# A change to a kernel

A Trainium2 kernel in Tile for eight cores. Each change is traced through the code before it is run; then its result is given, and at the end why.

## The inputs

From the reference program:

~~~python
kernel_name = 'mk_xattn_ffn_d1_seqx_r8_fc8fdf'
~~~

The reference program's inputs, by name, type and shape, before any split over the cores:

~~~text
x: bfloat16 [16, 64, 256]
ctx_2048: bfloat16 [16, 64, 256]
L0_xattn_w_in: bfloat16 [192, 64]
L0_xattn_b_in: bfloat16 [192]
L0_xattn_w_out: bfloat16 [64, 64]
L0_xattn_b_out: bfloat16 [64]
L0_xattn_w_ct: bfloat16 [64, 64]
L0_xattn_b_ct: bfloat16 [64]
L0_ffn_gate_w: bfloat16 [8, 256]
L0_ffn_w1: bfloat16 [8, 128, 256]
L0_ffn_w2: bfloat16 [8, 256, 128]
L0_ffn_w3: bfloat16 [8, 128, 256]
L0_ffn_ws1: bfloat16 [128, 256]
L0_ffn_ws2: bfloat16 [256, 128]
L0_ffn_ws3: bfloat16 [128, 256]
~~~

## The kernel

This version passes the check below.

~~~python
from concourse import mybir
from concourse.masks import make_identity
F32 = mybir.dt.float32
BF16 = mybir.dt.bfloat16
U32 = mybir.dt.uint32
ALU = mybir.AluOpType
ACTF = mybir.ActivationFunctionType
AX = mybir.AxisListType
ET = mybir.EngineType
LIMIT = 64.0 / 8.0**0.5
def input_shard_spec():
    b = (("core_a", "core_b", "hbm"), None, None)
    return {"x": b, "ctx_2048": b}
def kernel(tc, ins, outs):
    nc = tc.nc
    ins = {k: v[tuple(slice(None) for _ in v.shape)] for k, v in ins.items()}
    out = outs[0][:, :, :]
    with (
        tc.sbuf_pool(name="sb", bufs=1) as sb,
        tc.psum_pool(name="ps", bufs=1) as ps,
        tc.manual_schedule(engines={ET.PE, ET.DVE, ET.Activation, ET.Pool, ET.SP}),
    ):
        _body(tc, nc, ins, out, sb, ps)
def _body(tc, nc, ins, out, sb, ps):
    x = ins["x"].rearrange("b e t -> (b e) t")
    ctx = ins["ctx_2048"].rearrange("b e t -> (b e) t")
    w_in, b_in = ins["L0_xattn_w_in"], ins["L0_xattn_b_in"]
    w_out, b_out = ins["L0_xattn_w_out"], ins["L0_xattn_b_out"]
    w_ct, b_ct = ins["L0_xattn_w_ct"], ins["L0_xattn_b_ct"]
    gate_w = ins["L0_ffn_gate_w"]
    w1, w2, w3 = ins["L0_ffn_w1"], ins["L0_ffn_w2"], ins["L0_ffn_w3"]
    ws1, ws2, ws3 = ins["L0_ffn_ws1"], ins["L0_ffn_ws2"], ins["L0_ffn_ws3"]
    V, S, G, T, Y = nc.vector, nc.scalar, nc.gpsimd, nc.tensor, nc.sync
    def st(shape, dt, name):
        return sb.tile(shape, dt, name=name, tag=name)
    def pS(name, dt=F32):
        return ps.tile([128, 2, 512 if dt == F32 else 1024], dt, name=name, tag="S", bufs=3)
    def pO(c, name, dt=F32):
        return ps.tile([128, 512 if dt == F32 else 1024], dt, name=name, tag=f"o{c}", bufs=1)
    x_sb = st([128, 256], BF16, "x_sb")
    wq = st([128, 2, 64], BF16, "wq")
    wv = st([128, 2, 64], BF16, "wv")
    brow = st([128, 5, 2, 64], BF16, "brow")
    bd4s = st([128, 544], BF16, "bd4s")
    bd4 = bd4s[:, 0:512].rearrange("p (j f) -> p j f", j=4)
    def diag(t, u):
        return t[:].rearrange("p (j f) -> p j f", f=136)[:, :, 64 * u : 64 * u + 64].rearrange(
            "p j (h r) -> p j h r", r=32)[:, :, :, 0:8]
    bd = st([128, 5, 128], BF16, "bd")
    bc = st([128, 3, 1], BF16, "bc")
    bv = bc[:, 2, :]
    gw = st([8, 256], BF16, "gw")
    ctx_sb = st([128, 256], BF16, "ctx_sb")
    w1T = st([128, 2, 1152], BF16, "w1T")
    w3T = st([128, 2, 1152], BF16, "w3T")
    w2T = st([128, 1, 2304], BF16, "w2T")
    S.dma_start(out=wv[0:64, :, :], in_=w_in[128:192, :].unsqueeze(1).to_broadcast([64, 2, 64]))
    S.dma_start(out=wv[64:128, :, :], in_=w_out.unsqueeze(1).to_broadcast([64, 2, 64]))
    S.preload_act_table_set("natural_log_exp_and_others")
    Y.dma_start(out=x_sb[:], in_=x)
    Y.dma_start(out=wq[:], in_=w_in[0:128, :].unsqueeze(1).to_broadcast([128, 2, 64]))
    ones = st([128, 256], BF16, "ones")
    V.memset(ones[:], 1.0)
    V.memset(bd4s[:], 0.0)
    for d in range(2):
        Y.dma_start(out=bc[64 * d : 64 * d + 64, :, :], in_=b_in.rearrange("(a e o) -> e a o", a=3, o=1))
    ident = st([128, 128], BF16, "ident")
    make_identity(nc, ident[:])
    def brow_dma(a, na, src):
        Y.dma_start(out=brow[0:1, a : a + na, :, :],
                    in_=src.rearrange("(o a u e) -> o a u e", o=1, a=na, u=1).to_broadcast([1, na, 2, 64]))
    V.memset(bd[:], 0.0)
    eps = st([128, 1], F32, "eps")
    V.memset(eps[:], 1e-5)
    brow_dma(3, 1, b_out)
    Y.dma_start(out=gw[:], in_=gate_w)
    Y.dma_start(out=ctx_sb[:], in_=ctx)
    for d in range(2):
        Y.dma_start(out=bd[64 * d : 64 * d + 64, 4, 64 * d : 64 * d + 64], in_=w_ct)
    brow_dma(4, 1, b_ct)
    Y.dma_start_transpose(out=w1T[:, :, 0:128], in_=ws1)
    Y.dma_start_transpose(out=w3T[:, :, 0:128], in_=ws3)
    Y.dma_start_transpose(out=w1T[:, :, 128:1152], in_=w1.rearrange("e i d -> (e i) d"))
    Y.dma_start_transpose(out=w3T[:, :, 128:1152], in_=w3.rearrange("e i d -> (e i) d"))
    Y.dma_start_transpose(out=w2T[:, :, 0:256], in_=ws2)
    Y.dma_start_transpose(out=w2T[:, :, 256:2304], in_=w2.rearrange("e d i -> (e d) i"))
    mside = st([128, 64], BF16, "mside")
    mmain = st([128, 128], BF16, "mmain")
    vp = st([128, 2, 4, 4, 32], BF16, "vp")
    vs = st([128, 2, 4, 4, 32], BF16, "vs")
    onesp = st([128, 4, 32], BF16, "onesp")
    oness = st([128, 2, 4, 32], BF16, "oness")
    jmask = st([128, 4], F32, "jmask")
    bqm = st([128, 4], F32, "bqm")
    V.tensor_reduce(out=jmask[:], in_=ident[:].rearrange("p (g j d) -> p j g d", g=4, j=4), axis=AX.XY, op=ALU.add)
    G.tensor_tensor(out=bqm[:], in0=jmask[:], in1=bc[:, 0, :].to_broadcast([128, 4]), op=ALU.mult)
    G.affine_select(out=mmain[:], in_=ones[:, 0:128], pattern=[[1, 128]], compare_op=ALU.is_ge,
                    fill=0.0, base=64, channel_multiplier=-1)
    G.affine_select(out=mmain[:], in_=mmain[:], pattern=[[-1, 128]], compare_op=ALU.is_ge,
                    fill=0.0, base=64, channel_multiplier=1)
    G.affine_select(out=mside[0:64, :], in_=ones[0:64, 0:64], pattern=[[1, 64]], compare_op=ALU.is_ge,
                    fill=0.0, base=0, channel_multiplier=-1)
    G.affine_select(out=mside[64:128, :], in_=ones[64:128, 0:64], pattern=[[-1, 64]], compare_op=ALU.is_ge,
                    fill=0.0, base=0, channel_multiplier=1)
    G.memset(vs[:], 0.0)
    iota8 = st([128, 8], F32, "iota8")
    G.iota(iota8[:], pattern=[[1, 8]], base=0, channel_multiplier=0, allow_small_or_imprecise_dtypes=True)
    V.memset(onesp[:], 0.0)
    V.memset(oness[:], 0.0)
    for j in range(4):
        V.memset(onesp[:, j, 8 * j : 8 * j + 8], 1.0)
    for a in range(2):
        V.tensor_copy(out=oness[64 * a : 64 * a + 64, a], in_=onesp[64 * a : 64 * a + 64])
    stats1 = st([128, 6], F32, "stats1")
    mv1 = st([128, 2], F32, "mv1")
    stats2 = st([128, 2, 6], F32, "stats2")
    mv2 = st([128, 2], F32, "mv2")
    def ln_rstd(mv, n):
        lv = st([128, 1], F32, "lv" + n)
        rstd = st([128, 1], F32, "rstd" + n)
        S.activation(out=lv[:], in_=mv[:, 1:2], func=ACTF.Ln, bias=eps[:])
        S.activation(out=rstd[:], in_=lv[:], func=ACTF.Exp, scale=-0.5)
        return rstd
    def ln_apply(src, dst, mv, rstd):
        V.tensor_scalar(out=dst, in0=src, scalar1=mv[:, 0:1], scalar2=rstd[:], op0=ALU.subtract, op1=ALU.mult)
    dup = lambda t: t[:].rearrange("p a e -> p (a e)")
    warm = pS("warm")
    def dummy(t, k, n=128):
        for _ in range(k):
            T.matmul(t[:, 0, 0:n], ones[:, 0:128], ones[:, 0:n], start=True, stop=True)
    tp = pO(1, "tp", BF16)
    dummy(warm, 10, 256)
    tp2 = pO(0, "tp2", BF16)
    T.transpose(tp[:, 0:128], dup(wq), ident[:])
    T.transpose(tp2[:, 0:128], dup(wv), ident[:])
    dummy(warm, 3, 256)
    V.bn_stats(out=stats1[:], in_=x_sb[:])
    V.bn_aggr(out=mv1[:], in_=stats1[:])
    tq = tp[:, 0:128].rearrange("p (a e) -> p a e", a=2)
    tq2 = tp2[:, 0:128].rearrange("p (a e) -> p a e", a=2)
    rstd1 = ln_rstd(mv1, "1")
    hb = [slice(0, 64), slice(64, 128)]
    for d in range(2):
        V.tensor_copy(out=bd[hb[d], 0:2, hb[d]], in_=tq[hb[d]])
    for d in range(2):
        S.copy(out=bd[hb[d], 2:4, hb[d]], in_=tq2[hb[d]])
    xn = st([128, 256], BF16, "xn")
    ln_apply(x_sb[:], xn[:], mv1, rstd1)
    for d in range(2):
        V.tensor_copy(out=diag(bd4s, d)[hb[d]], in_=tq[hb[d], 0, :].rearrange("p (h j d) -> p j h d", h=2, j=4))
    b2 = brow[:].rearrange("p a b e -> p a (b e)")
    kq = pO(1, "kq")
    qo = [pS(f"qx{j}")[:, 0, 0:256] for j in range(3)] + [pO(0, "qx3")[:, 0:256]]
    T.matmul(kq[:, 0:256], bd[:, 1, :], xn[:], start=True, stop=True)
    for j in range(4):
        T.matmul(qo[j], bd4[:, j, :], xn[:], start=True, stop=True)
    V.memset(vp[:], 0.0)
    kT = st([128, 256], BF16, "kT")
    qm = st([128, 4, 256], BF16, "qm")
    gwT = st([128, 2, 2, 8], BF16, "gwT")
    V.tensor_copy(out=kT[:], in_=kq[:, 0:256])
    def q_act(j):
        S.activation(out=qm[:, j, :], in_=qo[j], func=ACTF.Identity, bias=bqm[:, j : j + 1])
    def q_dve(j):
        V.tensor_scalar_add(out=qm[:, j, :], in0=qo[j], scalar1=bqm[:, j : j + 1])
    q_act(0)
    q_dve(1)
    q_act(2)
    q_dve(3)
    SC = 1.0 / (8.0 ** 0.5)
    lnD = st([128, 256], F32, "lnD")
    rD = st([128, 256], F32, "rD")
    on = st([128, 256], BF16, "on")
    yT = st([128, 256], BF16, "yT")
    x2 = st([128, 256], F32, "x2")
    nb = st([128, 1], F32, "nb")
    bcol = st([128, 1], F32, "bcol")
    bctx = st([128, 256], BF16, "bctx")
    x2p = {}
    def x2_0(c):
        cs = slice(128 * c, 128 * c + 128)
        T.matmul(x2p[c], b2[0:1, 4, :], ones[0:1, 0:128], start=True, stop=False, skip_group_check=True)
        T.matmul(x2p[c], ident[:], x_sb[:, cs], start=False, stop=False, skip_group_check=True)
        T.matmul(x2p[c], bd[:, 4, :], bctx[:, cs], start=False, stop=False, skip_group_check=True)
    def x2_1(c):
        cs = slice(128 * c, 128 * c + 128)
        T.matmul(x2p[c], bd[:, 4, :], yT[:, cs], start=False, stop=True, skip_group_check=True)
    babs = st([128, 1], F32, "babs")
    def attention(n):
        od = {}
        started = set()
        def od_of(c):
            if c not in od:
                od[c] = pO(c, f"od{c}{n}")
            return od[c][:, 0:256].rearrange("p (a q) -> p a q", a=2)
        def pv_mm(c, g, dst, lhs, rhs, qs, last):
            first = (c, g) not in started
            started.add((c, g))
            T.matmul(od_of(c)[32 * g : 32 * g + 32, dst, qs], lhs, rhs, start=first, stop=last, skip_group_check=True)
        def s_mm(out, r, j, ks, qs):
            T.matmul(out, kT[r, ks], qm[r, j, qs], start=True, stop=True)
        def s_main(c, jp):
            ss = [pS(f"s{c}{jp}{pr}{n}") for pr in range(2)]
            cs = slice(128 * c, 128 * c + 128)
            for jj in range(2):
                for g in range(4):
                    s_mm(ss[g // 2][:, g % 2, 128 * jj : 128 * jj + 128], slice(32 * g, 32 * g + 32), 2 * jp + jj, cs, cs)
            return ss
        def s_side():
            ss = [pS(f"ss{pr}{n}") for pr in range(2)]
            for j in range(4):
                for g in range(4):
                    r = slice(32 * g, 32 * g + 32)
                    o_ = ss[g // 2][:, g % 2, 64 * j : 64 * j + 64]
                    s_mm(o_[0:64], r, j, slice(128, 192), slice(64, 128))
                    s_mm(o_[64:128], r, j, slice(64, 128), slice(128, 192))
            return ss
        def e(ss, mask, w, nm_):
            pms = []
            for pr in range(2):
                src = ss[pr][:, :, 0:256]
                p0 = st([128, 2, 256], BF16, f"p0{nm_}{pr}")
                pm = st([128, 2, 256], BF16, f"pm{nm_}{pr}")
                S.activation(out=p0[:], in_=src, func=ACTF.Exp, scale=SC)
                V.tensor_tensor(out=pm[:].rearrange("p g (j f) -> p (g j) f", f=w),
                                in0=p0[:].rearrange("p g (j f) -> p (g j) f", f=w),
                                in1=mask[:].unsqueeze(1).to_broadcast([128, 512 // w, w]), op=ALU.mult)
                pms.append(pm)
            return pms
        def v_main(pms, c, jp):
            for jj in range(2):
                j = 2 * jp + jj
                for dst in (1, 0):
                    for g in range(4):
                        pv_mm(c, g, dst, vp[:, c, g, j, :] if dst == 0 else onesp[:, j, :],
                              pms[g // 2][:, g % 2, 128 * jj : 128 * jj + 128], slice(0, 128),
                              j == 3 and dst == 0)
        def v_side(pms, a):
                for j in range(4):
                    for dst in (1, 0):
                        for g in range(4):
                            pv_mm(a, g, dst, vs[:, a, g, j, :] if dst == 0 else oness[:, a, j, :],
                                  pms[g // 2][:, g % 2, 64 * j : 64 * j + 64], slice(64 - 64 * a, 128 - 64 * a),
                                  False)
        def norm_a(c):
            cs = slice(128 * c, 128 * c + 128)
            S.activation(out=lnD[:, cs], in_=od_of(c)[:, 1], func=ACTF.Ln)
            S.activation(out=rD[:, cs], in_=lnD[:, cs], func=ACTF.Exp, scale=-1.0)
        def norm_b(c):
            cs = slice(128 * c, 128 * c + 128)
            V.tensor_tensor(out=on[:, cs], in0=od_of(c)[:, 0], in1=rD[:, cs], op=ALU.mult)
        po = {}
        def proj_a(c):
            cs = slice(128 * c, 128 * c + 128)
            T.matmul(po[c][:, 0, 0:128], bd[:, 3, :], on[:, cs], start=True, stop=True)
        def proj_b(c):
            cs = slice(128 * c, 128 * c + 128)
            V.scalar_tensor_tensor(out=yT[:, cs], in0=po[c][:, 0, 0:128], scalar=nb[:], in1=ctx_sb[:, cs],
                                   op0=ALU.max, op1=ALU.mult)
        def proj_c(c):
            V.bn_stats(out=stats2[:, c, :], in_=x2p[c])
            S.copy(out=x2[:, 128 * c : 128 * c + 128], in_=x2p[c])
        qkmax = st([128, 2], F32, "qkmax")
        s0 = s_main(0, 0)
        V.tensor_reduce(out=qkmax[:, 0:1], in_=kT[:], axis=AX.X, op=ALU.max, apply_absolute_value=True)
        s1 = s_side()
        pv = pO(0, "pv")
        for c in range(2):
            cs = slice(128 * c, 128 * c + 128)
            T.matmul(pv[:, cs], xn[:, cs], bd[:, 2, :], start=True, stop=True)
        T.matmul(pv[:, 256:257], bd[:, 3, :], bv, start=True, stop=False)
        T.matmul(pv[:, 256:257], b2[0:1, 3, :], ones[0:1, 0:1], start=False, stop=True)
        vpf = vp[:].rearrange("p c g j f -> p (c g) (j f)")
        vsrc = pv[:, 0:256].rearrange("p (cg j d) -> p cg j d", cg=8, j=4)
        for j in range(4):
            V.tensor_copy(out=vpf[:, :, 40 * j : 40 * j + 8], in_=vsrc[:, :, j, :])
        V.tensor_scalar_mul(out=nb[:], in0=pv[:, 256:257], scalar1=-1.0)
        G.tensor_copy(out=vs[0:64, 0], in_=vp[0:64, 1])
        G.tensor_copy(out=vs[64:128, 1], in_=vp[64:128, 0])
        G.tensor_scalar(out=bcol[:], in0=nb[:], scalar1=-1.0, scalar2=None, op0=ALU.mult)
        G.tensor_scalar(out=bctx[:], in0=ctx_sb[:], scalar1=bcol[:], scalar2=None, op0=ALU.mult)
        gp = pO(0, "gp", BF16)
        for c in range(2):
            T.transpose(gp[:, 8 * c : 8 * c + 8], gw[:, 128 * c : 128 * c + 128], ident[0:8, 0:8])
        p0 = e(s0, mmain, 128, "a")
        gpv = gp[:, 0:16].rearrange("p (c e) -> p c e", c=2)
        V.tensor_copy(out=gwT[:, :, 0, :], in_=gpv)
        V.tensor_scalar_mul(out=gwT[:, :, 1, :], in0=gpv, scalar1=-0.5)
        p1 = e(s1, mside, 64, "c")
        s2 = s_main(0, 1)
        v_main(p0, 0, 0)
        p2 = e(s2, mmain, 128, "b")
        s3 = s_main(1, 0)
        qu = pO(1, "qu")
        T.matmul(qu[:, 0:256], bd[:, 0, :], xn[:], start=True, stop=True)
        v_side(p1, 0)
        p3 = e(s3, mmain, 128, "d")
        s4 = s_main(1, 1)
        V.tensor_reduce(out=babs[:], in_=bc[:, 0, :], axis=AX.X, op=ALU.max, apply_absolute_value=True)
        V.tensor_reduce(out=qkmax[:, 1:2], in_=qu[:, 0:256], axis=AX.X, op=ALU.max, apply_absolute_value=True)
        v_side(p1, 1)
        v_main(p2, 0, 1)
        p4 = e(s4, mmain, 128, "e")
        norm_a(0)
        v_main(p3, 1, 0)
        norm_b(0)
        v_main(p4, 1, 1)
        for c in range(2):
            x2p[c] = od[c][:, 256:384]
            po[c] = pS(f"po{c}{n}")
        wm = pS("wm")
        dummy(wm, 2)
        proj_a(0)
        norm_a(1)
        x2_0(0)
        proj_b(0)
        dummy(wm, 4)
        x2_1(0)
        norm_b(1)
        dummy(wm, 3)
        proj_a(1)
        x2_0(1)
        proj_b(1)
        proj_c(0)
        dummy(wm, 4)
        x2_1(1)
        proj_c(1)
        dummy(wm, 12)
        return qkmax
    qkmax = attention("")
    prod = st([128, 1], F32, "prod")
    pmax = st([1, 1], F32, "pmax")
    flag = st([1, 1], mybir.dt.int32, "flag")
    G.tensor_tensor(out=babs[:], in0=babs[:], in1=qkmax[:, 1:2], op=ALU.add)
    G.tensor_tensor(out=prod[:], in0=qkmax[:, 0:1], in1=babs[:], op=ALU.mult)
    G.tensor_reduce(out=pmax[:], in_=prod[:], axis=AX.C, op=ALU.max)
    G.tensor_scalar(out=flag[:], in0=pmax[:], scalar1=LIMIT, scalar2=None, op0=ALU.is_gt)
    def tail(ds, o):
        S.activation(out=lnD[:], in_=ds[:], func=ACTF.Ln)
        S.activation(out=rD[:], in_=lnD[:], func=ACTF.Exp, scale=-1.0)
        V.tensor_tensor(out=on[:], in0=o, in1=rD[:], op=ALU.mult)
        pt = pS("ptf")
        T.matmul(pt[:, 0, 0:256], bd[:, 3, :], on[:], start=True, stop=True)
        V.scalar_tensor_tensor(out=yT[:], in0=pt[:, 0, 0:256], scalar=nb[:], in1=ctx_sb[:], op0=ALU.max, op1=ALU.mult)
        for c in range(2):
            x2_0(c)
            x2_1(c)
            V.bn_stats(out=stats2[:, c, :], in_=x2p[c])
            S.copy(out=x2[:, 128 * c : 128 * c + 128], in_=x2p[c])
    unsafe = nc.values_load(flag[0:1, 0:1], min_val=0, max_val=1)
    with tc.If(unsafe != 0):
        _row_max_fallback(nc, st, pS, pO, ident, ones, kT, qm, vp, tail)
    xn2 = st([128, 256], BF16, "xn2")
    V.bn_aggr(out=mv2[:], in_=stats2[:])
    rstd2 = ln_rstd(mv2, "2")
    S.preload_act_table_set("silu_and_others")
    wm = pS("wm2")
    xtp = pS("xtp", BF16)
    xnT = st([128, 2, 128], BF16, "xnT")
    dummy(wm, 24)
    for c in range(2):
        cs = slice(128 * c, 128 * c + 128)
        ln_apply(x2[:, cs], xn2[:, cs], mv2, rstd2)
        T.transpose(xtp[:, 0, cs], xn2[:, cs], ident[:])
    V.tensor_copy(out=xnT[:], in_=xtp[:, 0, 0:256].rearrange("p (c f) -> p c f", c=2))
    dummy(wm, 6)
    pg = [pO(0, "pg0"), pO(1, "pg1")]
    for a in range(2):
        for c in range(2):
            T.matmul(pg[a][:, 0:16], xnT[:, c, :], gwT[:, c].rearrange("p a e -> p (a e)"), start=(c == 0), stop=(c == 1))
    hs = []
    def h_mm(gi):
        h = pS(f"h{gi}")
        for a, w in ((0, w1T), (1, w3T)):
            for k in range(3):
                for c in range(2):
                    T.matmul(h[:, a, 128 * k : 128 * k + 128], w[:, c, (3 * gi + k) * 128 : (3 * gi + k + 1) * 128],
                             xnT[:, c, :], start=(c == 0), stop=(c == 1))
        hs.append(h)
    m8 = st([128, 8], F32, "m8")
    nmh = st([128, 1], F32, "nmh")
    t8 = st([128, 8], F32, "t8")
    den = st([128, 8], F32, "den")
    r8 = st([128, 8], F32, "r8")
    p8 = st([128, 8], F32, "p8")
    sm = st([128, 1], F32, "sm")
    rs = st([128, 1], F32, "rs")
    lr = st([128, 8], F32, "lr")
    cb = st([128, 8], F32, "cb")
    comb = st([128, 9], BF16, "comb")
    ix = st([128, 8], U32, "ix")
    sl = st([128, 9 * 128], BF16, "sl")
    u = st([128, 9 * 128], BF16, "u")
    gT = st([128, 9 * 128], BF16, "gT")
    cbs = st([128, 9 * 128], BF16, "cbs")
    g3 = [slice(384 * i, 384 * i + 384) for i in range(3)]
    def silu(gi):
        S.activation(out=sl[:, g3[gi]], in_=hs[gi][:, 0, 0:384], func=ACTF.Silu)
    def umul(gi):
        V.tensor_tensor(out=u[:, g3[gi]], in0=sl[:, g3[gi]], in1=hs[gi][:, 1, 0:384], op=ALU.mult)
    h_mm(0)
    h_mm(1)
    V.tensor_reduce(out=nmh[:], in_=pg[0][:, 8:16], axis=AX.X, op=ALU.min)
    S.activation(out=t8[:], in_=pg[1][:, 0:8], func=ACTF.Tanh, bias=nmh[:], scale=0.5)
    V.max(out=m8[:], in_=pg[0][:, 0:8])
    V.max_index(out=ix[:], in_max=m8[:], in_values=pg[0][:, 0:8])
    V.tensor_scalar(out=lr[:], in0=iota8[:], scalar1=ix[:, 0:1], scalar2=None, op0=ALU.is_equal)
    V.scalar_tensor_tensor(out=cb[:], in0=iota8[:], scalar=ix[:, 1:2], in1=lr[:], op0=ALU.is_equal, op1=ALU.add)
    V.tensor_scalar(out=den[:], in0=t8[:], scalar1=-1.0, scalar2=1.0, op0=ALU.mult, op1=ALU.add)
    V.reciprocal(out=r8[:], in_=den[:])
    V.tensor_scalar(out=p8[:], in0=r8[:], scalar1=-0.5, scalar2=0.0, op0=ALU.add, op1=ALU.add, accum_out=sm[:])
    V.tensor_tensor(out=comb[:, 1:9], in0=p8[:], in1=cb[:], op=ALU.mult)
    V.tensor_copy(out=comb[:, 0:1], in_=sm[:])
    silu(0)
    umul(0)
    silu(1)
    cB = [pO(0, "cB0"), pO(1, "cB1")]
    def cb_mm(gi, out):
        for k in range(3):
            e = 3 * gi + k
            T.matmul(out[:, 128 * k : 128 * k + 128], comb[:, e : e + 1].to_broadcast([128, 128]), ident[:],
                     start=True, stop=True)
    cb_mm(0, cB[0])
    cb_mm(1, cB[1])
    umul(1)
    V.reciprocal(out=rs[:], in_=sm[:])
    S.copy(out=cbs[:, g3[0]], in_=cB[0][:, 0:384])
    G.tensor_tensor(out=gT[:, g3[0]], in0=u[:, g3[0]], in1=cbs[:, g3[0]], op=ALU.mult)
    h_mm(2)
    cB2 = pO(0, "cB2")
    cb_mm(2, cB2)
    silu(2)
    S.copy(out=cbs[:, g3[1]], in_=cB[1][:, 0:384])
    umul(2)
    V.tensor_tensor(out=gT[:, g3[1]], in0=u[:, g3[1]], in1=cbs[:, g3[1]], op=ALU.mult)
    S.copy(out=cbs[:, g3[2]], in_=cB2[:, 0:384])
    V.tensor_tensor(out=gT[:, g3[2]], in0=u[:, g3[2]], in1=cbs[:, g3[2]], op=ALU.mult)
    py = pS("py")
    order = [0, 1, 2, 3, 4, 5, 6, 7, 8]
    for k in order:
        T.matmul(py[:, 0, 0:256], gT[:, 128 * k : 128 * k + 128], w2T[:, 0, 256 * k : 256 * k + 256],
                 start=(k == order[0]), stop=(k == order[-1]))
    yo = st([128, 256], BF16, "yo")
    V.scalar_tensor_tensor(out=yo[:], in0=py[:, 0, 0:256], scalar=rs[:], in1=x2[:], op0=ALU.mult, op1=ALU.add)
    every = st([128, 8, 256], BF16, "every")
    with tc.collective(replica_groups=[list(range(8))], shared_outs=[every[:]], sems=1) as cc:
        (recv,) = cc.sems
        cc.remote_dma_broadcast_einops(every[:], yo[:], remote_sem=recv, repeat="R p f -> S p R f")
        cc.wait_inc(recv, 16, acquire=[every[:]])
    Y.dma_start(out=out.rearrange("(r b) e t -> (b e) r t", r=8), in_=every[:])
def _row_max_fallback(nc, st, pS, pO, ident, ones, kT, qm, vp, tail):
    V, S, G, T = nc.vector, nc.scalar, nc.gpsimd, nc.tensor
    band = st([128, 2, 256], BF16, "band")
    G.memset(band[:], 1.0)
    for c in range(2):
        for sg in (1, -1):
            G.affine_select(out=band[:, c, :], in_=band[:, c, :], pattern=[[-sg, 256]], compare_op=ALU.is_ge,
                            fill=0.0, base=64 + sg * 128 * c, channel_multiplier=sg)
    off = st([128, 2, 256], F32, "off")
    V.tensor_scalar(out=off[:], in0=band[:], scalar1=-1.0, scalar2=1e30, op0=ALU.add, op1=ALU.mult)
    jm = st([128, 4], F32, "jm")
    V.tensor_reduce(out=jm[:], in_=ident[:].rearrange("p (g j d) -> p j g d", g=4, j=4), axis=AX.XY, op=ALU.add)
    km = st([128, 4, 256], BF16, "km")
    for j in range(4):
        V.tensor_scalar_mul(out=km[:, j, :], in0=kT[:], scalar1=jm[:, j : j + 1])
    qa = st([128, 256], BF16, "qa")
    qf = st([128, 256], F32, "qf")
    V.tensor_reduce(out=qf[:], in_=qm[:].rearrange("p j q -> p q j"), axis=AX.X, op=ALU.add)
    V.tensor_copy(out=qa[:], in_=qf[:])
    nmq = st([128, 2, 4, 32], BF16, "nmq")
    V.memset(nmq[:], 0.0)
    t = st([128, 4, 256], F32, "fbt")
    m = st([128, 2, 2], F32, "fbm")
    for jp in range(2):
        for pr in range(2):
            for c in range(2):
                s = pS(f"fb{jp}{pr}{c}")
                for gg in range(2):
                    r = slice(64 * pr + 32 * gg, 64 * pr + 32 * gg + 32)
                    T.matmul(s[:, gg, :], qa[r, 128 * c : 128 * c + 128],
                             km[r, 2 * jp : 2 * jp + 2, :].rearrange("p j k -> p (j k)"), start=True, stop=True)
                V.tensor_tensor(out=t[:], in0=s[:].rearrange("p g (j k) -> p (g j) k", j=2),
                                in1=off[:, c, :].unsqueeze(1).to_broadcast([128, 4, 256]), op=ALU.add)
                V.tensor_reduce(out=m[:].rearrange("p g j -> p (g j)"), in_=t[:], axis=AX.X, op=ALU.max)
                dst = nmq[:, c, 2 * pr : 2 * pr + 2, :].rearrange("p g (j r) -> p g j r", r=8)[:, :, 2 * jp : 2 * jp + 2, :]
                V.tensor_scalar_mul(out=dst[:, :, :, 0], in0=m[:], scalar1=-1.0)
                V.scalar_tensor_tensor(out=dst[:, :, :, 1], in0=m[:], scalar=-1.0, in1=dst[:, :, :, 0],
                                       op0=ALU.mult, op1=ALU.subtract)
    nmp = pS("nmp", BF16)
    for c in range(2):
        T.transpose(nmp[:, 0, 128 * c : 128 * c + 128], nmq[:, c].rearrange("p g r -> p (g r)"), ident[:])
    nm = st([128, 4, 256], BF16, "nm")
    for j in range(4):
        V.tensor_scalar_mul(out=nm[:, j, :], in0=nmp[:, 0, 0:256], scalar1=jm[:, j : j + 1])
    ds = st([128, 256], F32, "fbds")
    V.memset(ds[:], 0.0)
    od = pS("fbod")
    d, o = od[:, 0], od[:, 1, 0:256]
    for jp in range(2):
        for c in range(2):
            for pr in range(2):
                s = pS(f"fs{jp}{c}{pr}")
                for gg in range(2):
                    r = slice(64 * pr + 32 * gg, 64 * pr + 32 * gg + 32)
                    for l, src, first in ((kT[r, 128 * c : 128 * c + 128], qm, True), (ones[r, 0:128], nm, False)):
                        T.matmul(s[:, gg, :], l, src[r, 2 * jp : 2 * jp + 2, :].rearrange("p j k -> p (j k)"),
                                 start=first, stop=not first)
                cl = st([128, 2, 512], F32, "fbc")
                p = st([128, 4, 256], BF16, "fbp")
                V.tensor_scalar_min(out=cl[:], in0=s[:], scalar1=200.0)
                S.activation(out=p[:].rearrange("p a q -> p (a q)"), in_=cl[:].rearrange("p a q -> p (a q)"),
                             func=ACTF.Exp, scale=8.0**-0.5)
                V.tensor_tensor(out=p[:], in0=p[:], in1=band[:, c, :].unsqueeze(1).to_broadcast([128, 4, 256]),
                                op=ALU.mult)
                for gg in range(2):
                    g = 2 * pr + gg
                    gs = slice(32 * g, 32 * g + 32)
                    T.matmul(d[gs, :], ones[:, 0:32], p[:, 2 * gg : 2 * gg + 2, :].rearrange("p a q -> p (a q)"),
                             start=c == 0, stop=c == 1, skip_group_check=True)
                    for jj in range(2):
                        T.matmul(o[gs, :], vp[:, c, g, 2 * jp + jj, :], p[:, 2 * gg + jj, :],
                                 start=jp == 0 and c == 0 and jj == 0, stop=jp == 1 and c == 1 and jj == 1,
                                 skip_group_check=True)
        for jj in range(2):
            V.scalar_tensor_tensor(out=ds[:], in0=d[:, 256 * jj : 256 * jj + 256], scalar=jm[:, 2 * jp + jj : 2 * jp + jj + 1],
                                   in1=ds[:], op0=ALU.mult, op1=ALU.add)
    tail(ds, o)
~~~

## The check

Each version is built for the chip and then run in the instruction-level simulator with its race detector on. The run must end, and the outputs must be finite and agree with the reference within bounds. A version can fail by a data race, a semaphore race, a deadlock, NaN or inf, wrong values, a read of memory that it has not written, or a refusal by the build. The simulator fills memory that was never written with NaN and refuses most reads of bytes that still belong to an earlier tile. Tile gives a tile its slot at its first write; tiles of one tag take their slots in the order in which the code first writes them, while other ready work may be reordered; a deadlock over slots is found when the kernel is built.

## Change 1, to the kernel above

~~~diff
--- before.py
+++ after.py
@@ -54,8 +54,6 @@
     w1T = st([128, 2, 1152], BF16, "w1T")
     w3T = st([128, 2, 1152], BF16, "w3T")
     w2T = st([128, 1, 2304], BF16, "w2T")
-    S.dma_start(out=wv[0:64, :, :], in_=w_in[128:192, :].unsqueeze(1).to_broadcast([64, 2, 64]))
-    S.dma_start(out=wv[64:128, :, :], in_=w_out.unsqueeze(1).to_broadcast([64, 2, 64]))
     S.preload_act_table_set("natural_log_exp_and_others")
     Y.dma_start(out=x_sb[:], in_=x)
     Y.dma_start(out=wq[:], in_=w_in[0:128, :].unsqueeze(1).to_broadcast([128, 2, 64]))
@@ -66,6 +64,8 @@
         Y.dma_start(out=bc[64 * d : 64 * d + 64, :, :], in_=b_in.rearrange("(a e o) -> e a o", a=3, o=1))
     ident = st([128, 128], BF16, "ident")
     make_identity(nc, ident[:])
+    G.dma_start(out=wv[0:64, :, :], in_=w_in[128:192, :].unsqueeze(1).to_broadcast([64, 2, 64]))
+    G.dma_start(out=wv[64:128, :, :], in_=w_out.unsqueeze(1).to_broadcast([64, 2, 64]))
     def brow_dma(a, na, src):
         Y.dma_start(out=brow[0:1, a : a + na, :, :],
                     in_=src.rearrange("(o a u e) -> o a u e", o=1, a=na, u=1).to_broadcast([1, na, 2, 64]))
@@ -127,13 +127,12 @@
     warm = pS("warm")
     def dummy(t, k, n=128):
         for _ in range(k):
-            T.matmul(t[:, 0, 0:n], ones[:, 0:128], ones[:, 0:n], start=True, stop=True)
+            T.matmul(t[:, 0, 0:n] if len(t.shape) == 3 else t[:, 0:n], ones[:, 0:128], ones[:, 0:n], start=True, stop=True)
     tp = pO(1, "tp", BF16)
     dummy(warm, 10, 256)
     tp2 = pO(0, "tp2", BF16)
     T.transpose(tp[:, 0:128], dup(wq), ident[:])
-    T.transpose(tp2[:, 0:128], dup(wv), ident[:])
-    dummy(warm, 3, 256)
+    dummy(warm, 4, 256)
     V.bn_stats(out=stats1[:], in_=x_sb[:])
     V.bn_aggr(out=mv1[:], in_=stats1[:])
     tq = tp[:, 0:128].rearrange("p (a e) -> p a e", a=2)
@@ -142,23 +141,25 @@
     hb = [slice(0, 64), slice(64, 128)]
     for d in range(2):
         V.tensor_copy(out=bd[hb[d], 0:2, hb[d]], in_=tq[hb[d]])
-    for d in range(2):
-        S.copy(out=bd[hb[d], 2:4, hb[d]], in_=tq2[hb[d]])
     xn = st([128, 256], BF16, "xn")
     ln_apply(x_sb[:], xn[:], mv1, rstd1)
     for d in range(2):
         V.tensor_copy(out=diag(bd4s, d)[hb[d]], in_=tq[hb[d], 0, :].rearrange("p (h j d) -> p j h d", h=2, j=4))
     b2 = brow[:].rearrange("p a b e -> p a (b e)")
     kq = pO(1, "kq")
-    qo = [pS(f"qx{j}")[:, 0, 0:256] for j in range(3)] + [pO(0, "qx3")[:, 0:256]]
+    qo = [pS(f"qx{j}")[:, 0, 0:256] for j in range(3)] + [kq[:, 256:512]]
+    T.transpose(tp2[:, 0:128], dup(wv), ident[:])
+    for d in range(2):
+        S.copy(out=bd[hb[d], 2:4, hb[d]], in_=tq2[hb[d]])
     T.matmul(kq[:, 0:256], bd[:, 1, :], xn[:], start=True, stop=True)
-    for j in range(4):
+    for j in range(3):
         T.matmul(qo[j], bd4[:, j, :], xn[:], start=True, stop=True)
     V.memset(vp[:], 0.0)
     kT = st([128, 256], BF16, "kT")
     qm = st([128, 4, 256], BF16, "qm")
     gwT = st([128, 2, 2, 8], BF16, "gwT")
     V.tensor_copy(out=kT[:], in_=kq[:, 0:256])
+    T.matmul(qo[3], bd4[:, 3, :], xn[:], start=True, stop=True)
     def q_act(j):
         S.activation(out=qm[:, j, :], in_=qo[j], func=ACTF.Identity, bias=bqm[:, j : j + 1])
     def q_dve(j):
@@ -262,8 +263,6 @@
             S.copy(out=x2[:, 128 * c : 128 * c + 128], in_=x2p[c])
         qkmax = st([128, 2], F32, "qkmax")
         s0 = s_main(0, 0)
-        V.tensor_reduce(out=qkmax[:, 0:1], in_=kT[:], axis=AX.X, op=ALU.max, apply_absolute_value=True)
-        s1 = s_side()
         pv = pO(0, "pv")
         for c in range(2):
             cs = slice(128 * c, 128 * c + 128)
@@ -279,53 +278,56 @@
         G.tensor_copy(out=vs[64:128, 1], in_=vp[64:128, 0])
         G.tensor_scalar(out=bcol[:], in0=nb[:], scalar1=-1.0, scalar2=None, op0=ALU.mult)
         G.tensor_scalar(out=bctx[:], in0=ctx_sb[:], scalar1=bcol[:], scalar2=None, op0=ALU.mult)
-        gp = pO(0, "gp", BF16)
-        for c in range(2):
-            T.transpose(gp[:, 8 * c : 8 * c + 8], gw[:, 128 * c : 128 * c + 128], ident[0:8, 0:8])
+        s1 = s_side()
+        qu = pO(1, "qu")
+        dummy(qu, 8)
         p0 = e(s0, mmain, 128, "a")
-        gpv = gp[:, 0:16].rearrange("p (c e) -> p c e", c=2)
-        V.tensor_copy(out=gwT[:, :, 0, :], in_=gpv)
-        V.tensor_scalar_mul(out=gwT[:, :, 1, :], in0=gpv, scalar1=-0.5)
         p1 = e(s1, mside, 64, "c")
         s2 = s_main(0, 1)
+        dummy(qu, 8)
         v_main(p0, 0, 0)
         p2 = e(s2, mmain, 128, "b")
         s3 = s_main(1, 0)
-        qu = pO(1, "qu")
+        V.tensor_reduce(out=babs[:], in_=bc[:, 0, :], axis=AX.X, op=ALU.max, apply_absolute_value=True)
+        V.tensor_reduce(out=qkmax[:, 0:1], in_=kT[:], axis=AX.X, op=ALU.max, apply_absolute_value=True)
+        v_side(p1, 0)
         T.matmul(qu[:, 0:256], bd[:, 0, :], xn[:], start=True, stop=True)
-        v_side(p1, 0)
+        for c in range(2):
+            T.matmul(qu[:, 256 + 8 * c : 264 + 8 * c], gw[:, 128 * c : 128 * c + 128], ident[0:8, 0:8],
+                     start=True, stop=True)
         p3 = e(s3, mmain, 128, "d")
         s4 = s_main(1, 1)
-        V.tensor_reduce(out=babs[:], in_=bc[:, 0, :], axis=AX.X, op=ALU.max, apply_absolute_value=True)
         V.tensor_reduce(out=qkmax[:, 1:2], in_=qu[:, 0:256], axis=AX.X, op=ALU.max, apply_absolute_value=True)
+        gpv = qu[:, 256:272].rearrange("p (c e) -> p c e", c=2)
+        V.tensor_copy(out=gwT[:, :, 0, :], in_=gpv)
+        V.tensor_scalar_mul(out=gwT[:, :, 1, :], in0=gpv, scalar1=-0.5)
+        v_main(p2, 0, 1)
         v_side(p1, 1)
-        v_main(p2, 0, 1)
         p4 = e(s4, mmain, 128, "e")
         norm_a(0)
+        for c in range(2):
+            po[c] = pS(f"po{c}{n}")
+            x2p[c] = po[c][:, 1, 0:128]
+        x2_0(0)
         v_main(p3, 1, 0)
+        x2_0(1)
         norm_b(0)
         v_main(p4, 1, 1)
-        for c in range(2):
-            x2p[c] = od[c][:, 256:384]
-            po[c] = pS(f"po{c}{n}")
         wm = pS("wm")
-        dummy(wm, 2)
         proj_a(0)
         norm_a(1)
-        x2_0(0)
         proj_b(0)
         dummy(wm, 4)
         x2_1(0)
         norm_b(1)
-        dummy(wm, 3)
+        dummy(wm, 4)
         proj_a(1)
-        x2_0(1)
         proj_b(1)
         proj_c(0)
-        dummy(wm, 4)
+        dummy(wm, 6)
         x2_1(1)
         proj_c(1)
-        dummy(wm, 12)
+        dummy(wm, 6)
         return qkmax
     qkmax = attention("")
     prod = st([128, 1], F32, "prod")
@@ -342,7 +344,9 @@
         pt = pS("ptf")
         T.matmul(pt[:, 0, 0:256], bd[:, 3, :], on[:], start=True, stop=True)
         V.scalar_tensor_tensor(out=yT[:], in0=pt[:, 0, 0:256], scalar=nb[:], in1=ctx_sb[:], op0=ALU.max, op1=ALU.mult)
+        pt = pS("ptx")
         for c in range(2):
+            x2p[c] = pt[:, c, 0:128]
             x2_0(c)
             x2_1(c)
             V.bn_stats(out=stats2[:, c, :], in_=x2p[c])
@@ -357,13 +361,13 @@
     wm = pS("wm2")
     xtp = pS("xtp", BF16)
     xnT = st([128, 2, 128], BF16, "xnT")
-    dummy(wm, 24)
+    dummy(wm, 8)
     for c in range(2):
         cs = slice(128 * c, 128 * c + 128)
         ln_apply(x2[:, cs], xn2[:, cs], mv2, rstd2)
         T.transpose(xtp[:, 0, cs], xn2[:, cs], ident[:])
     V.tensor_copy(out=xnT[:], in_=xtp[:, 0, 0:256].rearrange("p (c f) -> p c f", c=2))
-    dummy(wm, 6)
+    dummy(wm, 4)
     pg = [pO(0, "pg0"), pO(1, "pg1")]
     for a in range(2):
         for c in range(2):
~~~

### Trace

**Step 1, the hunks in order.**
- wv loads: move from the `S` queue to the `G` queue, placed after `make_identity`.
- `dummy`: branches on the rank of the tile. The `tp2` transpose moves later and the warm count becomes 4.
- `bd[..., 2:4]` copies move down. `qx3` leaves tag o0 and becomes `kq[:, 256:512]` in o1. The j=3 matmul moves behind the `kT` copy.
- Attention: `gp` (o0) is gone, and the gate transpose becomes two matmuls into `qu[:, 256:272]` (o1). `qu` is opened early by dummies. `s_side`, the `qkmax` and `babs` reductions, and `v_side`/`v_main` are reordered.
- `x2p[c]` moves from `od[c][:, 256:384]` to `po[c][:, 1, 0:128]` (tag S). `x2_0` moves ahead, and dummy counts change.
- `tail`: gains a tile `ptx`. Dummy counts change after it.

**Step 2, wv.** Could `dup(wv)` be read before it lands? The reader is `T.transpose(tp2[:, 0:128], dup(wv), ident[:])`, after both `G.dma_start` calls, which write partitions 0:64 and 64:128. Tile tracks the dependence and waits. The earlier HWDGE load into a BF16 tile could not cast, so the source is already bf16. The Trainium skill's DMA page lists plain DMAs from GpSimd as legal; only transpose is barred there. No transpose is asked for.

**Step 3, tag o0 (one slot).** First writes run `tp2`, `pv`, `od0`, then `pg0`. `tp2` is now first written after the `tp` transpose and read by the two `S.copy` calls. ACT reaches those after `rstd1`, whose input comes from DVE and x_sb. `pv` waits for those copies, and its matmuls also need the `bd[:, 2]` they write. `od0` opens in `v_main(p0, 0, 0)` and waits for the four `vpf` copies and `nb`, all earlier on DVE. No cycle appears.

**Step 4, tag o1.** Order: `tp`, `kq`, `qu`, `od1`, `pg1`. `kq[:, 0:256]` is written, `V.tensor_copy(out=kT[:], ...)` reads it, and then `T.matmul(qo[3], ...)` writes columns 256:512 of the same bank. Does start=True spoil `kq`? It clears bits, not data, and the first group is finished. Do PE and DVE collide? Same-bank accesses by two engines within one tensor are serialized by Tile, and the copy precedes the matmul. The copy needs only the first matmul, so PE waiting on DVE is no cycle. `q_act(0)` and `q_act(2)` use S tiles; `q_dve(3)` reads `kq` last. 256 fp32 columns from 256 end at 512, exactly one 2 KiB bank.

**Step 5, qu.** `dummy(qu, 8)` has a two-dimensional tile, so it takes `t[:, 0:n]` with n=128. It waits for `q_dve(3)`, already queued on DVE and ACT-independent. Then `bd[:, 0, :]` overwrites 0:256. The two gate matmuls have lhsT `gw[:, 128c:128c+128]` of [8,128] and rhs [8,8], giving [128,8] at 256:264 and 264:272. Do their starts lose the earlier result? Each group is single, and only bits are cleared. The outcome is gw transposed in fp32; products with 1 are exact, and conversion back to bf16 and scaling by -0.5 are exact too. The `qkmax` reduction and `gpv` copies follow on DVE in the same bank as the last gate matmul, and bank tracking makes them wait for it.

**Step 6, od1 against qu.** `od1` is first written in `v_side(p1, 1)`, now after `v_main(p2, 0, 1)`. It needs the three `qu` readers on DVE. Those stand behind p3's masks, which need p3's exps, which need s3, issued earlier on PE. It can proceed.

**Step 7, tag S, three slots.** warm 0, qx0 1, qx1 2, qx2 0, s0 in 1 and 2, s1 in 0 and 1, s2 in 2 and 0, s3 in 1 and 2, s4 in 0 and 1. s1's second tile waits for the exp of s0's first, whose input is complete. s2 waits for p0[1] and p1[0]; s3 for p1[1] and p2[0]; s4 for p2[1] and p3[0]. Each source was computed earlier on PE, and ACT order is p0 to p4. Next, po0 takes slot 2 after p3[1], po1 slot 0 after p4[0], and wm slot 1 after p4[1]. `x2_0(0)` and `x2_0(1)` make po0 and po1 first written in that order, and wm follows at the dummies after `proj_a(0)`. The p4 exps precede `norm_a(0)` on ACT and do not need od. No slot cycle.

**Step 8, accumulation in od.** For c=0 the first matmul per g is still in `v_main(p0, 0, 0)`, dst=1, start=True. `v_side(p1, 0)` and `v_main(p2, 0, 1)` add. The latter has j=3 and dst=0, so it stops last. For c=1, `v_side(p1, 1)` starts on columns 0:64; later main matmuls overwrite clear columns and add on set ones. Swapping `v_main(p2, 0, 1)` with it touches another bank. Sums are unchanged.

**Step 9, x2p.** `x2_0(c)` starts a group in bank 1 of po[c], and `proj_a(c)` starts one in bank 0. Does the latter's start clear the open group? The zero region is one 2 KiB bank, and `po[c][:, 1]` is the other, so the partial sum survives. `x2_0` reads `bctx`, written by G after `nb`; x_sb, `bd[:, 4]` and `b2[0:1, 4]` come from DMAs issued far above. `x2_1(c)` adds and stops after `proj_b(c)`. `proj_c` reads by DVE and ACT on one bank, serialized. All 128 columns are written.

**Step 10, the rest.** `vs` copies precede `v_side(p1, 0)` through tracked writes. `qkmax` columns 0 and 1 and `babs` are all written before G reads them. In `tail`, `ptf` is read before `ptx` is written; `fbod` ends its life at `on`, so ptx finds a slot. Its two c halves lie in separate banks. Later, wm2, xtp, h0, h1 and h2 rotate as before.

**Step 11, weighing.** No fault was followed to a failure. The riskiest accesses are the shared banks of `kq` and `qu`; the first is closed by `T.matmul(qo[3], ...)` standing behind the `kT` copy, and the second by the readers standing behind the gate matmuls. The forecast is a pass.

Verdict before the run: it passes the check (chance of passing: 86 in 100).

### Result

The version passed the check.

## Why change 1 passed

A near version read memory that it had not written, or went out of bounds:

~~~text
concourse.bass_interp.WorkerFailure: Worker process crashed during simulation: 1 (exit code 1), 2 (exit code 1), 3 (exit code 1), 4 (exit code 1), 5 (exit code 1), 6 (exit code 1), 7 (exit code 1), 8 (exit code 1)
Worker 1 raised RuntimeError: Attempt to read data for psum tensor tp2_185 (id: 3) accessed memory that's uninitialized
(The other workers' errors are in this exception's `raised`, and on stderr.)
~~~

From that version to this one:

~~~diff
--- before.py
+++ after.py
@@ -142,6 +142,4 @@
     for d in range(2):
         V.tensor_copy(out=bd[hb[d], 0:2, hb[d]], in_=tq[hb[d]])
-    for d in range(2):
-        S.copy(out=bd[hb[d], 2:4, hb[d]], in_=tq2[hb[d]])
     xn = st([128, 256], BF16, "xn")
     ln_apply(x_sb[:], xn[:], mv1, rstd1)
@@ -152,4 +150,6 @@
     qo = [pS(f"qx{j}")[:, 0, 0:256] for j in range(3)] + [kq[:, 256:512]]
     T.transpose(tp2[:, 0:128], dup(wv), ident[:])
+    for d in range(2):
+        S.copy(out=bd[hb[d], 2:4, hb[d]], in_=tq2[hb[d]])
     T.matmul(kq[:, 0:256], bd[:, 1, :], xn[:], start=True, stop=True)
     for j in range(3):
~~~

The easiest place to break is the late fill of `tp2`. The change moves `T.transpose(tp2[:, 0:128], dup(wv), ident[:])` down past `ln_apply` and the `diag` copies. The two `S.copy(out=bd[hb[d], 2:4, hb[d]], in_=tq2[hb[d]])` calls must move with it, because `tq2` is only a view of `tp2` and a dependence can be drawn only on a write that the code has already issued. Here the copies stand directly after the transpose, so they wait for it, and the `pv` matmuls that need `bd[:, 2]` and `bd[:, 3]` follow.

In the near version the copies stay above the transpose. They read a tile with no writer yet, and the message names it: "Attempt to read data for psum tensor tp2_185 ... accessed memory that's uninitialized". The lines that differ are exactly the move of those copies. That a read of unwritten memory fails comes from the check; that the place of the copies in the code decides it is shown by the two versions.

The other moved accesses hold too. `qo[3]` shares a bank with `kq[:, 0:256]` but is written after the `kT` copy, and `x2p[c]` sits in bank 1 of `po[c]`, while `proj_a` starts in bank 0. By the Trainium skill's PSUM page a start clears bits of one 2 KiB bank only.

On a chip. No chip run of this version is shown, and a pass in the simulator leaves that open.

The trace in hindsight. Step 3 decided it: `tp2` is written by the moved transpose and read by the two `S.copy` calls. It does not say outright that the copies stand after the transpose, which is what the near run turns on.

One false phrase is in step 5: "already queued on DVE and ACT-independent". `q_dve(3)` reads `qo[3]`, whose matmul takes `xn`, and `xn` needs `rstd1` from two `S.activation` calls. No cycle follows, since those calls come earlier on ACT.

Slots of tag S recount as stated. The result settles the doubts over the shared banks of `kq` and `qu` for the simulator. Whether the arm with `ptx` was executed is not shown.

To carry over. When a change moves a PSUM producer later in the code, check that every reader, including one through a view under another name such as `tq2`, still stands after it.
